# A change to a kernel

A Trainium2 kernel in raw Bass. Each change is traced through the code before it is run; then its result is given, and at the end why.

## The inputs

From the reference program:

~~~python
kernel_name = 'mk_adaln_d2_jaxref_r8_0090d8'
~~~

The reference program's inputs, by name, type and shape:

~~~text
L0_attn_x: float32 [8, 512, 256]
L0_attn_Wq: float32 [16, 256, 16]
L0_attn_bq: float32 [16, 16]
L0_attn_Wk: float32 [4, 256, 16]
L0_attn_bk: float32 [4, 16]
L0_attn_Wv: float32 [4, 256, 16]
L0_attn_bv: float32 [4, 16]
L0_ffn_gate_w: float32 [64, 256]
L0_ffn_gate_bias: float32 [64]
L0_ffn_w_up_shared: float32 [256, 512]
L0_ffn_w_down_shared: float32 [512, 256]
L0_ffn_w1_experts: float32 [64, 256, 128]
L0_ffn_w2_experts: float32 [64, 128, 256]
L0_c: float32 [8, 256]
L0_wmod: float32 [256, 1536]
L1_attn_Wq: float32 [256, 256]
L1_attn_Wk: float32 [64, 256]
L1_attn_Wv: float32 [64, 256]
L1_attn_memory: float32 [64, 64]
L1_attn_memory_norm: float32 [64, 1]
L1_attn_memory_weight: float32 [1]
L1_ffn_router_w: float32 [32, 256]
L1_ffn_e_bias: float32 [32]
L1_ffn_W_gate: float32 [32, 256, 128]
L1_ffn_W_up: float32 [32, 256, 128]
L1_ffn_W_down: float32 [32, 128, 256]
L1_ffn_shared_gate: float32 [256, 256]
L1_ffn_shared_up: float32 [256, 256]
L1_ffn_shared_down: float32 [256, 256]
L1_c: float32 [8, 256]
L1_wmod: float32 [256, 1536]
~~~

## The kernel

This version passes the check below. Parts that the changes do not touch are left out, as marked.

~~~python
from contextlib import ExitStack
import numpy as np
import concourse.bass as bass
from concourse import mybir
F32 = mybir.dt.float32
BF16 = mybir.dt.bfloat16
I32 = mybir.dt.int32
ALU = mybir.AluOpType
ACT = mybir.ActivationFunctionType
AX = mybir.AxisListType
P = 128
B, S, C = 8, 512, 256
T = B * S
NT = T // P
QB = S // P
CC = C // P
NEG = -1.0e30
EPS = 1e-5
VW = 32
MROW = 96
KROWS = MROW + 3
NBUF = 4
PAIRS6 = [(0, 0), (0, 1), (1, 0), (1, 1), (0, 2), (2, 0)]
PAIRS9 = PAIRS6 + [(1, 2), (2, 1), (2, 2)]
ATT = [dict(g=4, d=16, pairs=PAIRS6, causal=True, scale=0.25),
# ... lines 26 to 30 left out
    def __init__(self, engine, sem, base=0):
        self.engine, self.sem, self.base, self.n = engine, sem, base, 0
# ... lines 33 to 36 left out
def setup(nc, mem, A):
    sb, d = mem.sb, mem.dram
    mem.ident = sb("ident", [P, P], F32)
    mem.identb = sb("identb", [P, P], BF16)
    mem.mask_q = sb("mask_q", [P, P], BF16)
    mem.mask_k = sb("mask_k", [P, P], BF16)
    mem.before = sb("before", [P, P], BF16)
    mem.onesb = sb("onesb", [P, P], BF16)
    mem.modT = sb("modT", [P, 2, 6 * CC, B], F32)
    mem.wq0 = sb("wq0", [P, CC, C], F32)
    mem.wk0 = sb("wk0", [P, CC, 64], F32)
    mem.wv0 = sb("wv0", [P, CC, 64], F32)
    mem.bq0 = sb("bq0", [P, CC], F32)
    mem.bk0 = sb("bk0", [64, 1], F32)
    mem.bv0 = sb("bv0", [P, 64], F32)
    mem.gbias = [sb("gbias0", [P, 64], F32), sb("gbias1", [P, 32], F32)]
    mem.wmem = sb("wmem", [P, 2], F32)
    mem.memr = sb("memr", [P, 2, 65], F32)
    turned = [("gwT", A["L0_ffn_gate_w"], 64), ("wqT", A["L1_attn_Wq"], 256), ("wkT", A["L1_attn_Wk"], 64),
# ... lines 56 to 59 left out
        mem.named[name] = sb(name, [P, CC, rows], F32)
    blocks = [(name, src, r, min(P, rows - r)) for name, src, rows in turned for r in range(0, rows, P)]
    NBK = len(blocks)
    mem.mod_d = d("mod_d", [2, B, 6 * C], F32)
# ... lines 64 to 207 left out
def prime(nc, sems):
    with nc.Block() as block:
        @block.gpsimd
        def _(pool):
            for sem in sems:
                nc.gpsimd.sem_inc(sem, 1)
def projections(nc, mem, l, x_src):
    a = ATT[l]
    G, D, R = a["g"], a["d"], len(a["pairs"])
# ... lines 217 to 221 left out
    with ExitStack() as c:
        def sb(n, s, t):
            return c.enter_context(nc.sbuf_tensor(f"{n}_a{l}", s, t))
        def sem(n):
            return mem.sem(f"a{l}_{n}")
# ... lines 227 to 247 left out
        x_in, var_ok, rstd_ok, xn_ok, turned, h_ok = (sem(n) for n in ("x_in", "var", "rstd", "xn", "turned", "h"))
        proj, q_full, part1, rest1, part2, part3 = (sem(n) for n in ("proj", "full", "p1", "r1", "p2", "p3"))
        v_ok, stored, own, low_ok, exp_ok, elu_ok, mem_ps, mem_ok, vset, st2 = (
            sem(n) for n in ("v", "stored", "own", "low", "exp", "elu", "memps", "mem", "vset", "pst"))
# ... lines 252 to 268 left out
        def _(v):
# ... lines 270 to 272 left out
            V.memset(vs[:, :, :, D:D + 1], 1.0).then_inc(vset, 1)
            v.wait_ge(vset, 2)
            with V.Fori(0, B) as b:
# ... lines 276 to 286 left out
                v.wait_ge(turned, b * CC + 1)
                for i in range(QB):
                    V.tensor_scalar(xn[:, i, :], x4[:, i, :], mv[:, i, 0:1], rstd[:, i:i + 1],
# ... lines 290 to 296 stand in the diff
                    n = P if m < 2 else GD
                    v.wait_ge(part1, b * 3 + m + 1)
                    V.tensor_tensor(rest[0:n, m, :], full[0:n, m, :], parts[0:n, m, 0, :], ALU.subtract).then_inc(rest1, 1)
                v.wait_ge(proj, b * 4 + 4 + 1)
                v.wait_ge(stored, b * 16 * NST + 1)
                o = vs[:, :, :, 0:D]
                i = ps_v[:, 0:QB * GD].rearrange("p (i g d) -> p i g d", g=G, d=D)
# ... lines 304 to 308 left out
                last.then_inc(v_ok, 1)
                for m in range(3):
                    n = P if m < 2 else GD
                    v.wait_ge(part2, b * 3 + m + 1)
                    V.tensor_tensor(parts[0:n, m, 2, :], rest[0:n, m, :], parts[0:n, m, 1, :], ALU.subtract).then_inc(part3, 1)
                if l == 1:
# ... lines 315 to 318 left out
                    V.tensor_scalar(elu[:, :, :], elu[:, :, :], -1.0, None, ALU.add).then_inc(elu_ok, 1)
                    for m in range(CC):
                        v.wait_ge(mem_ps, b * CC + m + 1)
                        for h in range(2):
# ... lines 323 to 329 stand in the diff
                                last = V.scalar_tensor_tensor(
                                    out=amem[:, i, qn * 64:(qn + 1) * 64], in0=ps_m[:, i // 2, i % 2, 65 * h:65 * h + 64],
                                    scalar=mem.wmem[:, 0:1], in1=rden[:, i, h:h + 1].to_broadcast([P, 64]),
                                    op0=ALU.mult, op1=ALU.mult)
                        last.then_inc(mem_ok, 1)
        @block.scalar
        def _(s):
            with nc.scalar.Fori(0, B) as b:
                s.wait_ge(stored, b * 16 * NST + 1)
                s.wait_ge(part3, b * 3 + 1)
# ... lines 340 to 352 stand in the diff
                    s.wait_ge(rest1, b * 3 + m + 1)
                    nc.scalar.activation(parts[0:n, m, 1, :], rest[0:n, m, :], ACT.Copy).then_inc(part2, 1)
                if l == 1:
                    s.wait_ge(low_ok, b + 1)
# ... lines 357 to 363 stand in the diff
                            n = 2 * m + half_m
                            dst = q_stack[bass.ds(b, 1), :, r * D:(r + 1) * D, :, :]
# ... lines 366 to 370 left out
                    s.dma_start(k_stack[bass.ds(b, 1), :, r * D:(r + 1) * D, :].rearrange("b g d s -> (b g) d s"),
                                parts[0:GD, 2, kp, :]).then_inc(stored, 16)
                s.dma_start(v_blocks[bass.ds(b, 1)].rearrange("b g p i w -> (b p) i g w"), vs[:, :, :, :]).then_inc(stored, 16)
                if l == 1:
                    s.wait_ge(mem_ok, b * 4 + 4 + 1)
# ... lines 376 to 378 left out
        def _(t):
            with nc.tensor.Fori(0, B) as b:
                t.wait_ge(xn_ok, b * QB + QB + 1)
                t.wait_ge(h_ok, b * CC + 1)
                for cc in range(CC):
                    for i in range(QB):
                        last = nc.tensor.transpose(ps_t[:, cc, i * P:(i + 1) * P], xn[:, i, cc * P:(cc + 1) * P], mem.ident[:, :])
                    last.then_inc(turned, 1)
                t.wait_ge(h_ok, b * CC + CC + 1)
                t.wait_ge(q_full, b * 3 + 1)
                t.wait_ge(v_ok, b + 1)
                for m in range(3):
# ... lines 391 to 394 left out
                    last.then_inc(proj, 1)
                for i in range(QB):
                    for cc in range(CC):
                        last = nc.tensor.matmul(ps_v[:, i * GD:(i + 1) * GD], hT[:, cc, i * P:(i + 1) * P], wv[:, cc, :],
# ... lines 399 to 405 stand in the diff
                            last = nc.tensor.matmul(ps_m[:, i // 2, i % 2, 0:130], elu[:, m, i * P:(i + 1) * P],
                                                    mem.memr[:, :, :].rearrange("p a n -> p (a n)"), start=True, stop=True)
                        last.then_inc(mem_ps, 1)
def attention(nc, mem, l):
    a = ATT[l]
    G, D, R, causal, scale = a["g"], a["d"], len(a["pairs"]), a["causal"], a["scale"]
    RD, U, NI = R * D, B * G, B * G // NBUF
# ... lines 413 to 416 left out
    with ExitStack() as c:
        def sb(n, s, t):
            return c.enter_context(nc.sbuf_tensor(f"{n}_b{l}", s, t))
        def sem(n):
            return mem.sem(f"b{l}_{n}")
        qs = [sb(f"qs{k}", [P, 4, S], BF16) for k in range(NBUF)]
        ks = [sb(f"ks{k}", [P, S], BF16) for k in range(NBUF)]
        vb = [sb(f"vb{k}", [P, QB, VW], F32) for k in range(NBUF)]
        pt = sb("pt", [P, 2, 4, S], F32)
        negmax = sb("negmax", [P, 2, 4, QB], F32)
        mparts = sb("mparts", [16, 3, P], BF16)
        mrest = sb("mrest", [16, P], F32)
        oT = sb("oT", [P, S], F32)
# ... lines 430 to 443 stand in the diff
            for k in range(NBUF):
                slot(k, 0, k, True, False)
            with engine.Fori(1, NI - 1) as it:
                for k in range(NBUF):
                    slot(it * NBUF + k, it, k, False, False)
            for k in range(NBUF):
                slot(U - NBUF + k, NI - 1, k, False, True)
        def ahead(it, k, n):
            return (k + n) % NBUF, it + (k + n) // NBUF
# ... lines 453 to 455 left out
        def _(sp):
            def load(u, k):
                sp.dma_start(qs[k][0:RD, :, :].rearrange("r j s -> r (j s)"), q_stack[bass.ds(u, 1)].rearrange("u r n -> (u r) n")).then_inc(ld[k], 16)
                sp.dma_start(ks[k][0:RD, :], k_stack[bass.ds(u, 1)].rearrange("u r n -> (u r) n")).then_inc(ld[k], 16)
                sp.dma_start(vb[k][:, :, :].rearrange("p i w -> p (i w)"), v_blocks[bass.ds(u, 1)].rearrange("u r n -> (u r) n")).then_inc(ld[k], 16)
            def max_rows(k):
                for p in range(3):
                    sp.dma_start(qs[k][MROW + p:MROW + p + 1, :, :].rearrange("a j (i q) -> a (j i) q", q=P),
                                 mparts[:, p, :]).then_inc(mrow[k], 16)
            def store(u, k):
                sp.dma_start(out_d[bass.ds(u, 1)].rearrange("u p n -> (u p) n"),
                             o_out[:, k % 2].rearrange("p i j d -> p (i j d)")).then_inc(o_stored[k % 2], 16)
# ... lines 468 to 488 stand in the diff
        @block.gpsimd
        def _(pool):
            for k in range(NBUF):
                nc.gpsimd.memset(qs[k][:, :, :], 0.0).then_inc(cleared, 1)
                nc.gpsimd.memset(ks[k][:, :], 0.0).then_inc(cleared, 1)
            pool.wait_ge(cleared, 2 * NBUF)
            for k in range(NBUF):
# ... lines 496 to 501 stand in the diff
                    lo, hi = cols(s)
                    if not (first and k == 0 and s < 2):
                        sc.wait_ge(pv_done, g - 1)
                    for pair in range(2):
# ... lines 506 to 587 stand in the diff
                for j in range(4):
# ... lines 589 to 629 stand in the diff
            slots(nc.tensor, slot)
            turn_out(U - 1)
def after_attention(nc, mem, l, x_src):
    G, D = ATT[l]["g"], ATT[l]["d"]
    E = MOE[l]["e"]
    HC = 4 if l == 0 else 2
    router = mem.named["gwT"] if l == 0 else mem.named["rwT"]
    with ExitStack() as c:
        def sb(n, s, t):
            return c.enter_context(nc.sbuf_tensor(f"{n}_c{l}", s, t))
        def sem(n):
            return mem.sem(f"c{l}_{n}")
# ... lines 642 to 646 left out
        t4 = sb("t4", [P, QB, C], F32)
# ... lines 648 to 668 left out
        (x_in, rows_in, w_in, own, x1_ok, var_ok, rstd_ok, xn_ok, turned, h_ok, hrow_ok, logit, ex_ok, score_ok,
         hid_ps, act_ok, hid_ok, down_ps, base_ok, h_st, base_st, init) = (
            sem(n) for n in ("x", "rows", "w", "own", "x1", "var", "rstd", "xn", "turned", "h", "hrow", "logit",
# ... lines 672 to 677 left out
        def _(sp):
# ... lines 679 to 681 left out
            with nc.sync.Fori(0, B) as b:
                sp.wait_ge(x1_ok, b + 1)
# ... lines 684 to 689 left out
                sp.wait_ge(base_ok, b + 1)
# ... lines 691 to 693 left out
        def _(pool):
            g = nc.gpsimd
            g.memset(half[:, :], -0.5).then_inc(init, 1)
            pool.wait_ge(init, 1)
            with g.Fori(0, B) as b:
# ... lines 699 to 703 left out
                g.tensor_tensor(hrows[:, :, :], xn[:, :, :], rows[:, 1, :].unsqueeze(1).to_broadcast([P, QB, C]), ALU.mult).then_inc(hrow_ok, 1)
                pool.wait_ge(hrow_ok, b * 2 + 1 + 1)
                g.tensor_tensor(hrows[:, :, :], hrows[:, :, :], rows[:, 0, :].unsqueeze(1).to_broadcast([P, QB, C]), ALU.add).then_inc(hrow_ok, 1)
        @block.vector
        def _(v):
            V = nc.vector
            with V.Fori(0, B) as b:
                do = Chain(v, own, b * K_OWN)
                v.wait_ge(base_ok, b + 1)
                v.wait_ge(x_in, (b + 1) * 16 * NL)
                if l == 0:
                    for i in range(QB):
                        last = V.tensor_tensor(t4[:, i, :].rearrange("p (g n) -> p g n", g=G), att[:, :, i, :],
                                               gate[:, :].rearrange("p (g n) -> p g n", g=G), ALU.mult)
                    do(last)
                else:
                    do(V.tensor_scalar(att[:, :, :, :], att[:, :, :, :], mem.wmem[:, 1:2], None, ALU.mult))
                    for i in range(QB):
                        last = V.tensor_tensor(t4[:, i, :].rearrange("p (j g d) -> p j g d", j=4, g=G),
                                               att[:, :, i, :].rearrange("p g (j d) -> p j g d", j=4),
                                               amem[:, i, :].rearrange("p (j g d) -> p j g d", j=4, g=G), ALU.add)
# ... lines 725 to 731 stand in the diff
                V.memset(mark[:, :], 0.0)
# ... lines 733 to 738 left out
                for i in range(QB):
                    V.tensor_scalar(xn[:, i, :], x1[:, i, :], mv[:, i, 0:1], rstd[:, i:i + 1],
                                    ALU.subtract, ALU.mult).then_inc(xn_ok, 1)
                for cc in range(CC):
# ... lines 743 to 749 stand in the diff
                    for h in range(HC):
# ... lines 751 to 757 stand in the diff
                    V.tensor_tensor(hid[:, :, :], hid[:, :, :], ps_u[:, 2:4, :], ALU.mult).then_inc(hid_ok, 1)
# ... lines 759 to 761 left out
                do(V.tensor_tensor(t4[:, :, :], ps_t[:, :, :].rearrange("p a (i c) -> p (a i) c", c=C),
                                   rows[:, 2, :].unsqueeze(1).to_broadcast([P, QB, C]), ALU.mult))
                V.tensor_tensor(base[:, :, :], t4[:, :, :], x1[:, :, :], ALU.add).then_inc(base_ok, 1)
                assert do.n == K_OWN
        @block.scalar
        def _(s):
            A = nc.scalar.activation
            with nc.scalar.Fori(0, B) as b:
                s.wait_ge(logit, b + 1)
                s.wait_ge(score_ok, b + 1)
                A(ex[:, :, :], ps_l[:, 0:QB * E].rearrange("p (i e) -> p i e", e=E), ACT.Exp, scale=-1.0).then_inc(ex_ok, 1)
                if l == 0:
                    s.wait_ge(hid_ok, b * HC + 1)
                    for h in range(HC):
                        s.wait_ge(hid_ps, b * HC + h + 1)
                        A(sig[:, h, :], ps_u[:, h, :], ACT.Relu).then_inc(act_ok, 1)
                else:
                    s.wait_ge(hid_ok, b + 1)
                    s.wait_ge(hid_ps, b * HC + HC)
# ... lines 781 to 787 stand in the diff
        @block.tensor
        def _(t):
            mm = nc.tensor.matmul
            if l == 0:
                t.wait_ge(w_in, 32)
            with nc.tensor.Fori(0, B) as b:
                t.wait_ge(base_ok, b + 1)
                t.wait_ge(xn_ok, b * QB + QB)
                for cc in range(CC):
                    for i in range(QB):
                        last = nc.tensor.transpose(ps_t[:, cc, i * P:(i + 1) * P], xn[:, i, cc * P:(cc + 1) * P], mem.ident[:, :])
                    last.then_inc(turned, 1)
                t.wait_ge(h_ok, b * CC + CC)
                t.wait_ge(ex_ok, b + 1)
# ... lines 802 to 805 left out
                t.wait_ge(act_ok, (b * HC if l == 0 else b) + 1)
# ... lines 807 to 818 left out
def routing(nc, mem, l):
    m = MOE[l]
    E, N, K, GS = m["e"], m["n"], m["k"], m["e"] // m["n"]
    with ExitStack() as c:
        def sb(n, s, t=F32):
            return c.enter_context(nc.sbuf_tensor(f"{n}_d{l}", s, t))
        def sem(n):
            return mem.sem(f"d{l}_{n}")
        biased = sb("biased", [P, NT, E])
        hi = [sb(f"hi{k}", [P, NT * N, GS // 2]) for k in range(2)]
        lo = [sb(f"lo{k}", [P, NT * N, GS // 2]) for k in range(2)]
# ... lines 830 to 853 left out
        own, init, picked, counted, listed, eid_ok, eid_st = (sem(n) for n in ("own", "init", "picked", "counted", "listed", "eid", "eidst"))
# ... lines 855 to 858 left out
        def _(pool):
            g = nc.gpsimd
            g.memset(lower[:, :, :], 1.0).then_inc(init, 1)
            pool.wait_ge(init, 1)
            g.affine_select(out=lower[:, :, :], in_=lower[:, :, :], compare_op=ALU.is_gt, fill=0.0, base=0,
                            pattern=[[1, N], [-1, N]], channel_multiplier=0).then_inc(init, 1)
            g.iota(tix[:, :], pattern=[[P, 2]], base=0, channel_multiplier=1, allow_small_or_imprecise_dtypes=True).then_inc(init, 1)
            g.iota(ebase[:, 0, :], pattern=[[m["cap"] or 0, E]], base=0, channel_multiplier=0, allow_small_or_imprecise_dtypes=True).then_inc(init, 1)
# ... lines 867 to 889 left out
        def _(v):
# ... lines 891 to 893 left out
            sc = mem.scores[:, :, 0:E]
# ... lines 895 to 1004 left out
def experts_any(nc, mem):
    TL, E = MOE[0]["tiles"], MOE[0]["e"]
    assert TL % 4 == 0
    with ExitStack() as c:
        def sb(n, s, t=F32):
            return c.enter_context(nc.sbuf_tensor(f"{n}_e0", s, t))
        def sem(n):
            return mem.sem(f"e0_{n}")
# ... lines 1013 to 1020 left out
        ps_x = c.enter_context(nc.psum_tensor("ps_x_e0", [P, 2, 512], F32))
        ps_h = c.enter_context(nc.psum_tensor("ps_h_e0", [P, 2, 512], F32))
        ps_r = c.enter_context(nc.psum_tensor("ps_r_e0", [P, 2, 512], F32))
        ps_y = c.enter_context(nc.psum_tensor("ps_y_e0", [P, 2, 512], F32))
        x_in = [sem(f"x{k}") for k in range(4)]
# ... lines 1026 to 1032 stand in the diff
        w1_d = mem.A["L0_ffn_w1_experts"].rearrange("e (c p) i -> p e c i", p=P)
        w2_d = mem.A["L0_ffn_w2_experts"].rearrange("e i c -> i e c")
        def slots(engine, slot):
            for k in range(4):
                slot(k, 0, k)
            with engine.Fori(1, TL // 4) as it:
                for k in range(4):
                    slot(it * 4 + k, it, k)
# ... lines 1041 to 1045 left out
        def _(sp):
# ... lines 1047 to 1055 left out
            def slot(s, it, k):
                if stage(s, 0) and (not isinstance(s, int) or s + 3 < TL):
                    if not (isinstance(s, int) and s < 1):
# ... lines 1059 to 1065 stand in the diff
            with nc.sync.Fori(1, TL // 4 - 1) as it:
                for k in range(4):
                    slot(it * 4 + k, it, k)
            for k in range(7):
                slot(TL - 4 + k, TL // 4 - 1 + k // 4, k % 4)
            for k in range(4):
                sp.wait_ge(y_st[k], 16 * (TL // 4) + 1)
        @block.tensor
        def _(t):
            mm = nc.tensor.matmul
            t.wait_ge(t_in, 16)
            t.wait_ge(w_in, 16 * 3 * (E // 8))
            def slot(s, it, k):
                if stage(s, 3):
                    n = s - 3
# ... lines 1081 to 1087 stand in the diff
                    q = (k - 2) % 2
                    t.wait_ge(r_ok, s - 1)
                    nc.tensor.transpose(ps_r[:, q, 0:P], r[:, q, :], mem.ident[:, :]).then_inc(r_turned, 1)
                if stage(s, 1):
                    e = nc.tensor.value_load(table[0:1, bass.ds(s - 1, 1)], min_val=0, max_val=E - 1)
                    q = (k - 1) % 2
                    t.wait_ge(xT_ok, s)
                    for cc in range(CC):
                        last = mm(ps_h[:, q, 0:P], xT[:, q, cc * P:(cc + 1) * P], w1[:, bass.ds(e, 1), cc, :].rearrange("p e c -> p (e c)"),
                                  start=(cc == 0), stop=(cc == CC - 1))
                    last.then_inc(h_ps, 1)
                if stage(s, 0):
                    t.wait_ge(x_in[k], it * 16 + 16)
                    for cc in range(CC):
                        last = nc.tensor.transpose(ps_x[:, k % 2, cc * P:(cc + 1) * P], xin[:, k, cc * P:(cc + 1) * P], mem.ident[:, :])
                    last.then_inc(x_turned, 1)
            slots(nc.tensor, slot)
        @block.vector
        def _(v):
            V = nc.vector
            def slot(s, it, k):
                if stage(s, 3):
                    v.wait_ge(y_ps, s - 2)
                    if not (isinstance(s, int) and s - 3 < 4):
                        v.wait_ge(y_st[(k - 3) % 4], (it - (1 if k < 3 else 0)) * 16 + 1)
                    V.tensor_copy(y[:, (k - 3) % 4, :], ps_y[:, (k - 3) % 2, 0:C]).then_inc(y_ok, 1)
                if stage(s, 0):
                    v.wait_ge(x_turned, s + 1)
                    if not (isinstance(s, int) and s < 2):
                        v.wait_ge(h_ps, s - 1)
                    V.tensor_copy(xT[:, k % 2, :], ps_x[:, k % 2, 0:C]).then_inc(xT_ok, 1)
# ... lines 1119 to 1121 left out
            def slot(s, it, k):
                if stage(s, 2):
                    q = (k - 2) % 2
                    a.wait_ge(r_turned, s - 1)
                    if not (isinstance(s, int) and s - 2 < 2):
                        a.wait_ge(y_ps, s - 3)
                    nc.scalar.activation(aT[:, q, :], ps_r[:, q, 0:P], ACT.Square).then_inc(aT_ok, 1)
                if stage(s, 1):
                    q = (k - 1) % 2
                    a.wait_ge(h_ps, s)
                    if not (isinstance(s, int) and s - 1 < 2):
                        a.wait_ge(r_turned, s - 2)
                    nc.scalar.activation(r[:, q, :], ps_h[:, q, 0:P], ACT.Relu).then_inc(r_ok, 1)
            slots(nc.scalar, slot)
def experts_capped(nc, mem):
    E, CAP = MOE[1]["e"], MOE[1]["cap"]
    R2 = CAP - P
    with ExitStack() as c:
        def sb(n, s, t=F32):
            return c.enter_context(nc.sbuf_tensor(f"{n}_e1", s, t))
        def sem(n):
            return mem.sem(f"e1_{n}")
        NB = 4
# ... lines 1145 to 1157 left out
        y_st = [sem(f"yst{k}") for k in range(2)]
        own, x_turned, xT_ok, g_ps, sig_ok, a_ok, y_ps, y_ok = (sem(n) for n in ("own", "xturn", "xT", "g", "sig", "a", "yps", "y"))
# ... lines 1160 to 1162 left out
        A = mem.A
        def slots(engine, slot, lead=0):
# ... lines 1165 to 1183 left out
            def slot(s, it, k):
                if not isinstance(s, int) or s + 2 < E:
                    if not (isinstance(s, int) and s < 2):
                        sp.wait_ge(y_ps, s - 1)
                    load(s + 2, (k + 2) % 4)
            slots(nc.sync, slot)
        @block.tensor
        def _(t):
            mm = nc.tensor.matmul
            def slot(s, it, k):
                if stage(s, 2):
                    q, b = k % 2, (k - 2) % 4
                    t.wait_ge(a_ok, s - 1)
                    if not (isinstance(s, int) and s - 2 < 2):
                        t.wait_ge(y_ok, s - 3)
                    mm(ps_y[:, q, 0:C], aT[:, q, 0:P], wd[:, b, :], start=True, stop=True)
                    mm(ps_y[0:R2, q, C:2 * C], aT[:, q, P:CAP], wd[:, b, :], start=True, stop=True, skip_group_check=True).then_inc(y_ps, 1)
                if stage(s, 1):
                    q, b = (k - 1) % 2, (k - 1) % 4
                    t.wait_ge(xT_ok, s)
                    for n in range(2):
                        for cc in range(CC):
                            last = mm(ps_g[:, q, n * CAP:(n + 1) * CAP], wgu[:, b, n, cc, :], xT[:, q, cc, :], start=(cc == 0), stop=(cc == CC - 1))
                    last.then_inc(g_ps, 1)
                if stage(s, 0):
                    q = k % 2
                    t.wait_ge(ld[k], it * 80 + 80)
                    for cc in range(CC):
                        nc.tensor.transpose(ps_x[:, q, cc * CAP:cc * CAP + P], xa[:, k, cc * P:(cc + 1) * P], mem.ident[:, :])
                        last = nc.tensor.transpose(ps_x[:, q, cc * CAP + P:(cc + 1) * CAP], xb[0:R2, k, cc * P:(cc + 1) * P], mem.ident[0:R2, 0:R2])
                    last.then_inc(x_turned, 1)
# ... lines 1215 to 1218 left out
            def slot(s, it, k):
                if stage(s, 0):
                    v.wait_ge(x_turned, s + 1)
                    if not (isinstance(s, int) and s < 2):
                        v.wait_ge(g_ps, s - 1)
                    V.tensor_copy(xT[:, k % 2, :, :], ps_x[:, k % 2, 0:CC * CAP].rearrange("p (c n) -> p c n", n=CAP)).then_inc(xT_ok, 1)
                if stage(s, 1):
                    q = (k - 1) % 2
                    n = s - 1
                    v.wait_ge(sig_ok, s)
                    do = Chain(v, own, n * 3)
                    do(V.tensor_scalar(sig[:, :], sig[:, :], 1.0, None, ALU.add))
                    do(V.reciprocal(sig[:, :], sig[:, :]))
                    do(V.tensor_tensor(gu[:, :], ps_g[:, q, 0:CAP], sig[:, :], ALU.mult))
                    if not (isinstance(s, int) and n < 2):
                        v.wait_ge(y_ps, s - 2)
                    V.tensor_tensor(aT[:, q, :], gu[:, :], ps_g[:, q, CAP:2 * CAP], ALU.mult).then_inc(a_ok, 1)
# ... lines 1236 to 1238 left out
            def slot(s, it, k):
                if stage(s, 2):
                    q = k % 2
                    a.wait_ge(y_ps, s - 1)
                    if not (isinstance(s, int) and s - 2 < 2):
                        a.wait_ge(y_st[q], (it * 2 + k // 2 - 1) * 32)
                    nc.scalar.activation(y[:, q, 0, :], ps_y[:, q, 0:C], ACT.Copy)
                    nc.scalar.activation(y[0:R2, q, 1, :], ps_y[0:R2, q, C:2 * C], ACT.Copy).then_inc(y_ok, 1)
                    a.wait_ge(y_ok, s - 1)
                    a.dma_start(ys[bass.ds(s - 2, 1), 0:P].rearrange("e r c -> (e r) c"), y[:, q, 0, :]).then_inc(y_st[q], 16)
                    a.dma_start(ys[bass.ds(s - 2, 1), P:CAP].rearrange("e r c -> (e r) c"), y[0:R2, q, 1, :]).then_inc(y_st[q], 16)
                if stage(s, 1):
                    q = (k - 1) % 2
                    a.wait_ge(g_ps, s)
                    if not (isinstance(s, int) and s - 1 < 1):
                        a.wait_ge(a_ok, s - 1)
                    nc.scalar.activation(sig[:, :], ps_g[:, q, 0:CAP], ACT.Exp, scale=-1.0).then_inc(sig_ok, 1)
# ... lines 1256 to 1258 left out
def combine(nc, mem, l, dst):
    K = MOE[l]["k"]
    with ExitStack() as c:
        def sb(n, s, t=F32):
            return c.enter_context(nc.sbuf_tensor(f"{n}_f{l}", s, t))
        def sem(n):
            return mem.sem(f"f{l}_{n}")
        NB = 4
# ... lines 1267 to 1273 left out
        st = [sem(f"st{k}") for k in range(NB)]
        own, done, gates = sem("own"), sem("done"), sem("gates")
# ... lines 1276 to 1318 left out
def clear_slots(nc, mem):
    with ExitStack() as c:
        zero = c.enter_context(nc.sbuf_tensor("zero", [P, 16 * C], F32))
        cleared = mem.sem("z_cleared")
# ... lines 1323 to 1335 left out
class Memory:
# ... lines 1337 to 1340 left out
    def sem(self, name):
        self.sems.append(self.nc.alloc_semaphore(name))
        return self.sems[-1]
# ... lines 1344 to 1351 left out
        mem = Memory(nc, ctx)
        mem.A = A
        mem.q_stack = [mem.dram(f"q_stack{l}", [B, a["g"], len(a["pairs"]) * a["d"], 4, S], BF16) for l, a in enumerate(ATT)]
        mem.k_stack = [mem.dram(f"k_stack{l}", [B, a["g"], len(a["pairs"]) * a["d"], S], BF16) for l, a in enumerate(ATT)]
        mem.v_blocks = [mem.dram(f"v_blocks{l}", [B, a["g"], P, QB, VW], F32) for l, a in enumerate(ATT)]
        mem.att_d = [mem.dram(f"att_d{l}", [B, a["g"], P, QB * 4 * a["d"]], F32) for l, a in enumerate(ATT)]
        mem.amem_d = mem.dram("amem_d", [B, S, C], F32)
        mem.h_d = mem.dram("h_d", [B, S, C], F32)
        mem.base_d = mem.dram("base_d", [B, S, C], F32)
        mem.x2_d = mem.dram("x2_d", [B, S, C], F32)
        mem.xs_d = mem.dram("xs_d", [SLOTS[0] + 1, C], F32)
        mem.ys_d = mem.dram("ys_d", [SLOTS[0] + 1, C], F32)
        mem.eid_d = mem.dram("eid_d", [MOE[0]["tiles"]], I32)
        mem.scores = mem.sb("scores", [P, NT, 64], F32)
        mem.wk = mem.sb("wk", [P, NT, 8], F32)
        mem.gidx = mem.sb("gidx", [P, NT, 8], I32)
        mem.zeroed = ctx.enter_context(nc.semaphore("zeroed"))
        mem.zero_count = 16 * (SLOTS[0] // (16 * P) + 2)
# ... lines 1370 to 1384 left out
def kernel(**inputs):
# ... lines 1386 to 1391 left out
    for name, value in inputs.items():
        a = _np.ascontiguousarray(value)
        arrays[f"in_{name}"] = a
        A[name] = nc.dram_tensor(f"in_{name}", a.shape, _mybir.dt.from_np(a.dtype), kind="ExternalInput").ap()
# ... lines 1396 to 1399 left out
~~~

## The check

Each version is built for the chip and then run in the instruction-level simulator with its race detector on. The run must end, and the outputs must be finite and agree with the reference within bounds. A version can fail by a data race, a semaphore race, a deadlock, NaN or inf, wrong values, a read of memory that it has not written, or a refusal by the build. The simulator fills memory that was never written with NaN and refuses most reads of bytes that still belong to an earlier tile.

## Change 1, to the kernel above

~~~diff
--- before.py
+++ after.py
@@ -290,7 +290,7 @@
                                     ALU.subtract, ALU.mult).then_inc(xn_ok, 1)
                 v.wait_ge(proj, b * 4 + 1)
                 for cc in range(CC):
-                    v.wait_ge(turned, b * CC + cc + 1 + 1)
+                    v.wait_ge(turned, b * CC + cc + 2)
                     V.tensor_scalar(hT[:, cc, :], ps_t[:, cc, :], mem.modT[:, l, 2 + cc, bass.ds(b, 1)],
                                     mem.modT[:, l, 0 + cc, bass.ds(b, 1)], ALU.mult, ALU.add).then_inc(h_ok, 1)
                 for m in range(3):
@@ -323,7 +323,7 @@
                             den = ps_m[:, :, :, :].rearrange("p a i n -> p (a i) n")[:, :, 65 * h + 64]
                             last = V.reciprocal(rden[:, :, h], den)
                         last.then_inc(mem_ok, 1)
-                        v.wait_ge(mem_ok, b * 4 + 2 * m + 1 + 1)
+                        v.wait_ge(mem_ok, b * 4 + 2 * m + 2)
                         for i in range(QB):
                             for h in range(2):
                                 qn = 2 * m + h
@@ -340,13 +340,13 @@
                 s.wait_ge(elu_ok, b * l + 1)
                 for m in range(3):
                     n = P if m < 2 else GD
-                    s.wait_ge(proj, b * 4 + m + 1 + 1)
+                    s.wait_ge(proj, b * 4 + m + 2)
                     bias = (mem.bq0[:, m:m + 1] if m < 2 else mem.bk0[:, :]) if l == 0 else 0.0
                     if l == 0:
                         nc.scalar.activation(full[0:n, m, :], ps_q[0:n, m, :], ACT.Identity, bias=bias).then_inc(q_full, 1)
                     else:
                         nc.scalar.activation(full[0:n, m, :], ps_q[0:n, m, :], ACT.Copy).then_inc(q_full, 1)
-                    s.wait_ge(q_full, b * 3 + m + 1 + 1)
+                    s.wait_ge(q_full, b * 3 + m + 2)
                     nc.scalar.activation(parts[0:n, m, 0, :], full[0:n, m, :], ACT.Copy).then_inc(part1, 1)
                 for m in range(3):
                     n = P if m < 2 else GD
@@ -357,7 +357,7 @@
                     nc.scalar.activation(low[:, :, :], low[:, :, :], ACT.Exp).then_inc(exp_ok, 1)
                 s.wait_ge(part2, b * 3 + 3)
                 s.wait_ge(part3, b * 3 + 3 + 1)
-                s.wait_ge(v_ok, b + 1 + 1)
+                s.wait_ge(v_ok, b + 2)
                 for r, (qp, kp) in enumerate(a["pairs"]):
                     for m in range(CC):
                         for half_m in range(2):
@@ -399,7 +399,7 @@
                                                 start=(cc == 0), stop=(cc == CC - 1))
                 last.then_inc(proj, 1)
                 if l == 1:
-                    t.wait_ge(elu_ok, b + 1 + 1)
+                    t.wait_ge(elu_ok, b + 2)
                     for m in range(CC):
                         t.wait_ge(mem_ok, b * 4 + 2 * m + 1)
                         for i in range(QB):
@@ -430,14 +430,18 @@
         rsum = sb("rsum", [P, QB, 4], F32)
         o_out = sb("o_out", [P, 2, QB, 4, D], F32)
         st = c.enter_context(nc.psum_tensor(f"st_b{l}", [P, 4, 512], F32))
-        mx = c.enter_context(nc.psum_tensor(f"mx_b{l}", [P, 2, 512], F32))
+        side = c.enter_context(nc.psum_tensor(f"side_b{l}", [P, 3, 512], F32))
         pv = c.enter_context(nc.psum_tensor(f"pv_b{l}", [P, 512], F32))
-        turn = c.enter_context(nc.psum_tensor(f"turn_b{l}", [P, 512], F32))
         ld = [sem(f"loaded{k}") for k in range(NBUF)]
         mrow = [sem(f"mrow{k}") for k in range(NBUF)]
-        mx_done, reduced, st_done, exp_done, pv_done = (sem(n) for n in ("mx", "red", "st", "exp", "pv"))
-        m_turned, m_ready, own, evac, o_turned, o_ready_pre, o_ready, init, cleared = (
-            sem(n) for n in ("mT", "mready", "own", "evac", "oT", "rsum", "oready", "init", "cleared"))
+        mx_done, items, st_done, exp_done, pv_done = (sem(n) for n in ("mx", "items", "st", "exp", "pv"))
+        m_turned, own, evac, o_turned, quotients, init, cleared = (
+            sem(n) for n in ("mT", "own", "evac", "oT", "rsum", "init", "cleared"))
+        ITEMS, TURN_MAX, TURN_OUT = 18, 4, 13
+        def item(u, pos):
+            return (u + 2) * ITEMS + pos
+        def score_pos(s, j):
+            return s * 4 + j + (1 if s > 0 else 0) + (1 if s > 2 else 0)
         o_stored = [sem(f"ostored{k}") for k in range(2)]
         block = c.enter_context(nc.Block())
         def slots(engine, slot):
@@ -468,21 +472,21 @@
             sp.wait_ge(init, NBUF)
             for k in range(NBUF):
                 load(k, k)
-            sp.wait_ge(m_ready, 1)
+            sp.wait_ge(items, item(-1, TURN_MAX) + 1)
             max_rows(0)
             def slot(u, it, k, first, last):
                 k1, _ = ahead(it, k, 1)
                 if not (last and k == NBUF - 1):
-                    sp.wait_ge(m_ready, u + 2)
+                    sp.wait_ge(items, item(u, TURN_MAX) + 1)
                     max_rows(k1)
                 if not (first and k == 0):
-                    sp.wait_ge(o_ready, u)
+                    sp.wait_ge(items, item(u, TURN_OUT) + 1)
                     store(u - 1, (k - 1) % NBUF)
                 if not last:
                     sp.wait_ge(pv_done, u * QB + QB)
                     load(u + NBUF, k)
             slots(nc.sync, slot)
-            sp.wait_ge(o_ready, U)
+            sp.wait_ge(items, item(U, TURN_OUT) + 1)
             store(U - 1, NBUF - 1)
             for k in range(2):
                 sp.wait_ge(o_stored[k], 8 * U)
@@ -496,6 +500,11 @@
                 nc.gpsimd.memset(ks[k][96:128, :], 1.0).then_inc(init, 1)
         @block.scalar
         def _(sc):
+            def evacuate(u, fresh):
+                sc.wait_ge(pv_done, u * QB + QB)
+                if not fresh:
+                    sc.wait_ge(o_turned, u)
+                nc.scalar.activation(oT[:, :], pv[:, :], ACT.Copy).then_inc(evac, 1)
             def slot(u, it, k, first, last):
                 for s in range(QB):
                     g = u * QB + s
@@ -506,82 +515,88 @@
                         sc.wait_ge(st_done, g * 2 + pair + 1)
                         nc.scalar.activation(pt[:, s % 2, 2 * pair:2 * pair + 2, lo:hi], st[:, 2 * pair:2 * pair + 2, lo:hi],
                                              ACT.Exp, scale=scale).then_inc(exp_done, 1)
+                    if s == 0 and not (first and k == 0):
+                        evacuate(u - 1, first and k == 1)
             slots(nc.scalar, slot)
+            evacuate(U - 1, False)
         @block.vector
         def _(v):
             V = nc.vector
-            def reduce_max(vu, k, s):
+            def reduce_max(vu, k, s, j):
                 w = (s + 1) * P if causal else S
-                for j in range(4):
-                    n = vu * 16 + s * 4 + j
-                    v.wait_ge(mx_done, n + 1)
-                    V.tensor_reduce(negmax[:, k % 2, j, s:s + 1], mx[:, j % 2, 0:w], axis=AX.X, op=ALU.max, negate=True).then_inc(reduced, 1)
-            def split_max(u, it, k, never_sent):
+                v.wait_ge(mx_done, vu * 16 + s * 4 + j + 1)
+                V.tensor_reduce(negmax[:, k % 2, j, s:s + 1], side[:, score_pos(s, j) % 3, 0:w],
+                                axis=AX.X, op=ALU.max, negate=True).then_inc(items, 1)
+            def split_max(u, it, k, fresh):
+                m = side[0:16, TURN_MAX % 3, 0:P]
                 v.wait_ge(m_turned, u + 1)
-                if not never_sent:
+                if not fresh:
                     kp, ip = (k - 1) % NBUF, it - (1 if k == 0 else 0)
                     v.wait_ge(mrow[kp], ip * 48 + 48)
                 do = Chain(v, own, u * 3)
-                do(V.tensor_copy(mparts[:, 0, :], turn[0:16, 0:P]))
-                do(V.tensor_tensor(mrest[:, :], turn[0:16, 0:P], mparts[:, 0, :], ALU.subtract))
+                do(V.tensor_copy(mparts[:, 0, :], m))
+                do(V.tensor_tensor(mrest[:, :], m, mparts[:, 0, :], ALU.subtract))
                 do(V.tensor_copy(mparts[:, 1, :], mrest[:, :]))
-                V.tensor_tensor(mparts[:, 2, :], mrest[:, :], mparts[:, 1, :], ALU.subtract).then_inc(m_ready, 1)
-            def evacuate(u):
-                v.wait_ge(pv_done, u * QB + QB)
-                V.tensor_copy(oT[:, :], pv[:, :]).then_inc(evac, 1)
+                V.tensor_tensor(mparts[:, 2, :], mrest[:, :], mparts[:, 1, :], ALU.subtract).then_inc(items, 1)
             def finish(u, it, k, early):
                 v.wait_ge(o_turned, u + 1)
                 if not early:
                     v.wait_ge(o_stored[k % 2], it * 32 + 16 * (k // 2))
-                t4 = turn[:, :].rearrange("p (i j w) -> p i j w", i=QB, w=VW)
-                V.reciprocal(rsum[:, :, :], t4[:, :, :, D]).then_inc(o_ready_pre, 1)
-                v.wait_ge(o_ready_pre, u + 1)
+                t4 = side[:, TURN_OUT % 3, :].rearrange("p (i j w) -> p i j w", i=QB, w=VW)
+                V.reciprocal(rsum[:, :, :], t4[:, :, :, D]).then_inc(quotients, 1)
+                v.wait_ge(quotients, u + 1)
                 V.tensor_tensor(o_out[:, k % 2], t4[:, :, :, 0:D],
-                                rsum[:, :, :].unsqueeze(3).to_broadcast([P, QB, 4, D]), ALU.mult).then_inc(o_ready, 1)
-            for vu in range(2):
-                for s in range(QB):
-                    reduce_max(vu, vu, s)
-                if vu == 0:
-                    split_max(0, 0, 0, True)
-            def slot(u, it, k, first, last):
+                                rsum[:, :, :].unsqueeze(3).to_broadcast([P, QB, 4, D]), ALU.mult).then_inc(items, 1)
+            def none(n, count=1):
+                v.wait_ge(items, n)
+                V.sem_inc(items, count)
+            def slot(u, it, k, first, last, lead=False):
                 k1, i1 = ahead(it, k, 1)
                 k2, i2 = ahead(it, k, 2)
                 for s in range(QB):
-                    if s == 0 and not (first and k == 0):
-                        evacuate(u - 1)
                     if not (last and k >= NBUF - 2):
-                        reduce_max(u + 2, k2, s)
-                    if s == 0 and not (last and k == NBUF - 1):
-                        split_max(u + 1, i1, k1, False)
-                    if s == 2 and not (first and k == 0):
-                        finish(u - 1, it - (1 if k == 0 else 0), (k - 1) % NBUF, first and k < 3)
+                        for j in range(4):
+                            reduce_max(u + 2, k2, s, j)
+                    else:
+                        none(item(u, score_pos(s, 0)), 4)
+                    if s == 0:
+                        if (lead and u == -2) or (last and k == NBUF - 1):
+                            none(item(u, TURN_MAX))
+                        else:
+                            split_max(u + 1, 0 if lead else i1, 0 if lead else k1, lead)
+                    if s == 2:
+                        if lead or (first and k == 0):
+                            none(item(u, TURN_OUT))
+                        else:
+                            finish(u - 1, it - (1 if k == 0 else 0), (k - 1) % NBUF, first and k < 3)
+            for u in (-2, -1):
+                slot(u, 0, u % NBUF, False, False, True)
             slots(V, slot)
-            evacuate(U - 1)
+            none(item(U, 0), TURN_OUT)
             finish(U - 1, NI - 1, NBUF - 1, False)
         @block.tensor
         def _(t):
             mm = nc.tensor.matmul
-            def max_scores(vu, k, s, static):
+            def max_scores(vu, k, s, j, static):
                 w = (s + 1) * P if causal else S
-                for j in range(4):
-                    n = vu * 16 + s * 4 + j
-                    if not (static and n < 2):
-                        t.wait_ge(reduced, n - 1)
-                    last = mm(mx[:, j % 2, 0:w], qs[k][0:MROW, j, s * P:(s + 1) * P], ks[k][0:MROW, 0:w], start=True, stop=not causal)
-                    if causal:
-                        last = mm(mx[:, j % 2, s * P:w], mem.identb[:, :], mem.mask_q[:, :], start=False, stop=True)
-                    last.then_inc(mx_done, 1)
-            def key_scores(u, k, s, static):
+                n = item(vu - 2, score_pos(s, j))
+                if not (static and n < 3):
+                    t.wait_ge(items, n - 2)
+                bank = score_pos(s, j) % 3
+                last = mm(side[:, bank, 0:w], qs[k][0:MROW, j, s * P:(s + 1) * P], ks[k][0:MROW, 0:w], start=True, stop=not causal)
+                if causal:
+                    last = mm(side[:, bank, s * P:w], mem.identb[:, :], mem.mask_q[:, :], start=False, stop=True)
+                last.then_inc(mx_done, 1)
+            def key_scores(u, k, s, pair, static):
                 lo, hi = cols(s)
                 g = u * QB + s
-                for pair in range(2):
-                    if not (static and g < 1):
-                        t.wait_ge(exp_done, g * 2 + pair - 1)
-                    for j in (2 * pair, 2 * pair + 1):
-                        last = mm(st[:, j, lo:hi], ks[k][0:KROWS, s * P:(s + 1) * P], qs[k][0:KROWS, j, lo:hi], start=True, stop=not causal)
-                        if causal:
-                            last = mm(st[:, j, lo:lo + P], mem.identb[:, :], mem.mask_k[:, :], start=False, stop=True)
-                    last.then_inc(st_done, 1)
+                if not (static and g < 1):
+                    t.wait_ge(exp_done, g * 2 + pair - 1)
+                for j in (2 * pair, 2 * pair + 1):
+                    last = mm(st[:, j, lo:hi], ks[k][0:KROWS, s * P:(s + 1) * P], qs[k][0:KROWS, j, lo:hi], start=True, stop=not causal)
+                    if causal:
+                        last = mm(st[:, j, lo:lo + P], mem.identb[:, :], mem.mask_k[:, :], start=False, stop=True)
+                last.then_inc(st_done, 1)
             def values(u, k, s):
                 lo, hi = cols(s)
                 t.wait_ge(exp_done, u * 2 * QB + 2 * s + 2)
@@ -589,41 +604,50 @@
                     last = mm(pv[32 * j:32 * j + VW, lo:hi], vb[k][:, s, :], pt[:, s % 2, j, lo:hi], start=(s == 0), stop=(s == QB - 1))
                 last.then_inc(pv_done, 1)
             def turn_max(u, k):
-                t.wait_ge(reduced, u * 16 + 16)
-                nc.tensor.transpose(turn[0:16, 0:P], negmax[:, k % 2].rearrange("p j s -> p (j s)"), mem.ident[:, :]).then_inc(m_turned, 1)
+                t.wait_ge(items, item(u - 1, TURN_MAX) - 2)
+                nc.tensor.transpose(side[0:16, TURN_MAX % 3, 0:P], negmax[:, k % 2].rearrange("p j s -> p (j s)"),
+                                    mem.ident[:, :]).then_inc(m_turned, 1)
             def turn_out(u):
                 t.wait_ge(evac, u + 1)
-                t.wait_ge(m_ready, u + 3) if not (isinstance(u, int) and u + 3 > U) else t.wait_ge(m_ready, U)
+                t.wait_ge(items, item(u + 1, TURN_OUT) - 2)
                 for i in range(QB):
-                    last = nc.tensor.transpose(turn[:, i * P:(i + 1) * P], oT[:, i * P:(i + 1) * P], mem.ident[:, :])
+                    last = nc.tensor.transpose(side[:, TURN_OUT % 3, i * P:(i + 1) * P], oT[:, i * P:(i + 1) * P], mem.ident[:, :])
                 last.then_inc(o_turned, 1)
             for vu in range(2):
                 t.wait_ge(ld[vu], 48)
                 for s in range(QB):
-                    max_scores(vu, vu, s, True)
-                if vu == 0:
-                    turn_max(0, 0)
+                    for j in range(4):
+                        max_scores(vu, vu, s, j, True)
+                    if vu == 1 and s == 0:
+                        turn_max(0, 0)
             t.wait_ge(mrow[0], 48)
-            key_scores(0, 0, 0, True)
+            for pair in range(2):
+                key_scores(0, 0, 0, pair, True)
             def slot(u, it, k, first, last):
                 k1, i1 = ahead(it, k, 1)
                 k2, i2 = ahead(it, k, 2)
+                ahead_max = not (last and k >= NBUF - 2)
+                ahead_keys = not (last and k == NBUF - 1)
                 for s in range(QB):
-                    if not (last and k >= NBUF - 2):
+                    if ahead_max:
                         if s == 0:
                             t.wait_ge(ld[k2], i2 * 48 + 48)
-                        max_scores(u + 2, k2, s, False)
-                    if s < QB - 1:
-                        key_scores(u, k, s + 1, False)
-                    elif not (last and k == NBUF - 1):
+                        max_scores(u + 2, k2, s, 0, False)
+                    if s == QB - 1 and ahead_keys:
                         t.wait_ge(mrow[k1], i1 * 48 + 48)
-                        key_scores(u + 1, k1, 0, False)
+                    for pair in range(2):
+                        if s < QB - 1:
+                            key_scores(u, k, s + 1, pair, False)
+                        elif ahead_keys:
+                            key_scores(u + 1, k1, 0, pair, False)
+                        if ahead_max:
+                            max_scores(u + 2, k2, s, 1 + pair, False)
                     if s == 0 and not (first and k == 0):
                         t.wait_ge(evac, u)
                     values(u, k, s)
+                    if ahead_max:
+                        max_scores(u + 2, k2, s, 3, False)
                     if s == 0 and not (last and k == NBUF - 1):
-                        if not (first and k == 0):
-                            t.wait_ge(o_ready, u - 1) if not (first and k == 1) else None
                         turn_max(u + 1, k1)
                     if s == 2 and not (first and k == 0):
                         turn_out(u - 1)
@@ -725,7 +749,7 @@
                     do(last)
                     do(V.tensor_tensor(t4[:, :, :], t4[:, :, :], gate[:, :].unsqueeze(1).to_broadcast([P, QB, C]), ALU.mult))
                 V.tensor_tensor(x1[:, :, :], x4[:, :, :], t4[:, :, :], ALU.add).then_inc(x1_ok, 1)
-                v.wait_ge(x1_ok, b + 1 + 1)
+                v.wait_ge(x1_ok, b + 2)
                 for i in range(QB):
                     last = V.bn_stats(stats[:, i, :], x1[:, i, :])
                 do(last)
@@ -743,7 +767,7 @@
                     v.wait_ge(turned, b * CC + cc + 1)
                     V.tensor_scalar(hT[:, cc, :], ps_t[:, cc, :], mem.modT[:, l, 8 + cc, bass.ds(b, 1)],
                                     mem.modT[:, l, 6 + cc, bass.ds(b, 1)], ALU.mult, ALU.add).then_inc(h_ok, 1)
-                v.wait_ge(ex_ok, b + 1 + 1)
+                v.wait_ge(ex_ok, b + 2)
                 do(V.tensor_scalar(ex[:, :, :], ex[:, :, :], 1.0, None, ALU.add))
                 V.reciprocal(mem.scores[:, bass.ds(b * QB, QB), 0:E], ex[:, :, :]).then_inc(score_ok, 1)
                 if l == 0:
@@ -751,7 +775,7 @@
                         v.wait_ge(act_ok, b * HC + h + 1 + 1)
                         V.tensor_tensor(hid[:, h, :], sig[:, h, :], sig[:, h, :], ALU.mult).then_inc(hid_ok, 1)
                 else:
-                    v.wait_ge(act_ok, b + 1 + 1)
+                    v.wait_ge(act_ok, b + 2)
                     do(V.tensor_scalar(sig[:, :, :], sig[:, :, :], 1.0, None, ALU.add))
                     do(V.reciprocal(sig[:, :, :], sig[:, :, :]))
                     do(V.tensor_tensor(hid[:, :, :], ps_u[:, 0:2, :], sig[:, :, :], ALU.mult))
@@ -781,7 +805,7 @@
                     A(sig[:, :, :], ps_u[:, 0:2, :], ACT.Exp, scale=-1.0).then_inc(act_ok, 1)
                 s.wait_ge(hrow_ok, b * 2 + 2 + 1)
                 s.dma_start(mem.h_d[bass.ds(b, 1)].rearrange("b (i p) c -> (b p) i c", p=P), hrows[:, :, :]).then_inc(h_st, 16)
-                s.wait_ge(base_ok, b + 1 + 1)
+                s.wait_ge(base_ok, b + 2)
                 s.dma_start(mem.base_d[bass.ds(b, 1)].rearrange("b (i p) c -> (b p) i c", p=P), base[:, :, :]).then_inc(base_st, 16)
             s.wait_ge(h_st, 16 * B + 1)
             s.wait_ge(base_st, 16 * B + 1)
@@ -1026,7 +1050,7 @@
         y_st = [sem(f"yst{k}") for k in range(4)]
         w_in, t_in, x_turned, xT_ok, h_ps, r_ok, r_turned, aT_ok, y_ps, y_ok = (
             sem(n) for n in ("w", "t", "xturn", "xT", "h", "r", "rturn", "aT", "yps", "y"))
-        prime(nc, y_st)
+        prime(nc, y_st + [y_ok])
         block = c.enter_context(nc.Block())
         xs = mem.xs_d[1:1 + TL * P, :].rearrange("(t p) c -> t p c", p=P)
         ys = mem.ys_d[1:1 + TL * P, :].rearrange("(t p) c -> t p c", p=P)
@@ -1059,7 +1083,7 @@
                         sp.wait_ge(x_turned, s)
                     load(s + 3, (k + 3) % 4)
                 if stage(s, 3):
-                    sp.wait_ge(y_ok, s - 2)
+                    sp.wait_ge(y_ok, s - 2 + 1)
                     sp.dma_start(ys[bass.ds(s - 3, 1)].rearrange("t p c -> (t p) c"), y[:, (k - 3) % 4, :]).then_inc(y_st[(k - 3) % 4], 16)
             for k in range(4):
                 slot(k, 0, k)
@@ -1081,7 +1105,7 @@
                     e = nc.tensor.value_load(table[0:1, bass.ds(n, 1)], min_val=0, max_val=E - 1)
                     t.wait_ge(aT_ok, s - 2)
                     if not (isinstance(s, int) and n < 2):
-                        t.wait_ge(y_ok, s - 4)
+                        t.wait_ge(y_ok, s - 4 + 1)
                     q = (k - 3) % 2
                     mm(ps_y[:, q, 0:C], aT[:, q, :], w2[:, bass.ds(e, 1), :].rearrange("p e c -> p (e c)"), start=True, stop=True).then_inc(y_ps, 1)
                 if stage(s, 2):
~~~

### Trace

1. Hunks in order.
- Lines 290 to 399 and 725 to 781: `+ 1 + 1` becomes `+ 2` on `turned`, `mem_ok`, `proj`, `q_full`, `v_ok`, `elu_ok`, `x1_ok`, `ex_ok`, `act_ok`, `base_ok`.
- Allocation: `mx` (2 banks) and `turn` (1 bank) become `side` (3 banks). `items` replaces `reduced`, `m_ready` and `o_ready`; `quotients` replaces `o_ready_pre`.
- Sync: waits move to `items`.
- Scalar: gains `evacuate` (`pv` to `oT`, increments `evac`).
- Vector: `side` banks, `none()`, lead slots u = -2, -1.
- Tensor: interleaved `max_scores` and `key_scores`; new waits in `turn_max` and `turn_out`; the `o_ready` wait is removed.
- `experts_any`: `y_ok` primed, two waits raised by 1.

2. The `+ 2` hunks give the same integers. PSUM in `attention` is 4 + 3 + 1 = 8 banks, as was 4 + 2 + 1 + 1. ScalarE may read PSUM, so `activation(oT, pv, Copy)` is legal.

3. Numbering. `item(u, pos) = (u+2)*18 + pos`. `score_pos`: s=0 gives 0..3, s=1 gives 5..8, s=2 gives 9..12, s=3 gives 14..17; 4 is `TURN_MAX`, 13 is `TURN_OUT`. As 18 is a multiple of 3, item n uses bank n % 3; both turns use bank 1. Vector increments `items` once per position, in position order, so the count is n+1 after item n. U = 32 for l=0.

4. Bank reuse. `max_scores` for item n waits `items >= n - 2`, so item n-3, the bank's last reader, is complete. Item 3 waits 1; item 5 waits 3; item 36 (slot 0) waits 34. `turn_max` writes item 4's bank after item 1; `turn_out` writes item 13's bank after item 10. Item 7 waits on `split_max`, whose increment sits on its last instruction, which follows the `m` reads through the `Chain`. Item 16 waits on `finish`, whose increment is on the last reader of `t4`. Vector reads wait on `mx_done`, `m_turned` and `o_turned`. Banks are closed.

5. `none()`. It waits for `items >= n` before `sem_inc`, so the sequencer increment cannot pass an unfinished reduce. Slot -2: `none(4)`, `none(13)`. Slot 30: `none(576, 4)`, then `split_max(31)` gives 581, `none(581, 4)`, `none(585, 4)`, `finish(29)` gives 590, `none(590, 4)` gives 594. After slot 31 the count is 612; `none(item(32,0)=612, 13)` gives 625, `finish(31)` gives 626, and sync waits `item(32,13)+1 = 626`. `turn_out(31)` waits `item(32,13)-2 = 623`, inside the jump of 13 but met by that single increment alone. Counts agree.

6. Scalar `evacuate(u)`. Write of `oT` waits `o_turned >= u`, so `turn_out(u-1)` has read it; `fresh` skips this only for u=0. Read of `pv` waits `pv_done >= 4u+4`; `values(u+1, 0)` waits `evac >= u+1`. Cycle? Scalar issues both exps of (u, s=0), needing `key_scores(u,0)` from tensor slot u-1, then evacuates u-1, needing `values(u-1,3)` and `turn_out(u-2)`, also slot u-1. Tensor slot u needs `exp_done` 8u+1 and 8u+2 for `key_scores(u,1)`, both before the evacuate. No cycle.

7. `negmax` read by `turn_max(u)`. Does its wait still cover the writers? Old line: `t.wait_ge(reduced, u * 16 + 16)`, all 16 reduces of unit u. New line: `t.wait_ge(items, item(u - 1, TURN_MAX) - 2)` = (u+1)*18 + 2. The reduces of unit u are items u*18 .. u*18+17. For u=0 the wait is 20, items 0..19 done; for u=31 it is 578 against 558..575. Covered. The parity: lead slot -2 has k=2, k2=0; slot -1 has k=3, k2=1, matching units 0 and 1.

8. `negmax` overwrite after the transpose. `turn_max(u+1)` reads `negmax[:, (u+1)%2]`; the next writer is `reduce_max(u+3)` in vector slot u+1, after `split_max(u+1)` waited `m_turned >= u+2`. In slot u, vector writes unit u+2, parity u % 2, the other half; its reader `turn_max(u)` was awaited in slot u-1. Ordered.

9. `mparts`. `split_max(u)` waits `mrow[kp] >= ip*48+48`; u=1 waits `mrow[0] >= 48`, u=4 has k1=0, i1=1, so `mrow[3] >= 48`. Sync slot u waits `item(u,4)+1`, the increment of `split_max(u+1)`; the first wait is `item(-1,4)+1 = 23`, from `split_max(0)`. The lead call passes `fresh`. `max_rows(k1)` writes `qs` rows 96..98 while `max_scores` reads `0:MROW`, disjoint; the previous reader `key_scores(u-3)` is behind `pv_done` waited before `load`. Sound.

10. `o_out`. Sync slot u waits `item(u,13)+1`, the increment of `finish(u-1)`, then stores u-1. `finish` keeps the `o_stored` wait. Previously `rsum` of the next `finish` came after tensor's waits; now `o_turned >= u+1` comes from `turn_out(u)`, which waited item 10 of slot u+1, later in count than item 13 of slot u. The chain covers the `rsum` read. `mrest` likewise: `turn_max(u+1)` waits a count beyond `split_max(u)`.

11. Tensor against vector deadlock. Tensor order per slot is positions 0,1,2,3,4(turn),5..12,13(turn),14..17, the same as vector's. At s=3 tensor issues position 14, then waits `mrow[k1]`; sync sends it after item 4 of the slot, having first passed `pv_done >= 4u` of slot u-1. Available. Sync's store waits item 13, needing `turn_out(u-1)` at s=2, before `values(u,3)`, which `load` awaits afterwards. `ld[k2]` for unit u+2 was loaded in sync slot u-2. In the prologue `turn_max(0)` follows item 21, waits 20; item 23 waits 21; item 25 waits 23, `split_max(0)`, which needs only `m_turned`. Every wait looks backward.

12. Is the meaning of each `items` count unique? Increments come from vector instructions and `sem_inc`. An instruction after `none()` issues only after the sequencer passed the `sem_inc`. The Trainium skill, "PSUM — Partial Sum Buffer", states the VectorE queue is strict FIFO, and warns that a sequencer increment is no completion signal; the wait in `none()` answers that warning. Item 4's increment follows item 3's through the `Chain` waits on later vector instructions, item 13's through `quotients`. Consecutive reduces are ordered by the queue, as `reduced` was. The body of `Chain` is left out.

13. Written-bits. Each `max_scores` group opens with `start=True` over `0:w`, setting the bits that the mask matmul adds onto at `s*P:w`; the two are adjacent on tensor, with no other write to that bank between. Reduces read only `0:w`. `pv` keeps its four quadrant groups, and interleaved matmuls go to other banks.

14. `y_ok`. Priming adds 1. Vector increments once per tile n = s-3. Sync: store of tile n needs n+1 increments = s-2, plus prime = s-1. Tensor: tile n-2 copied means s-4 increments, plus 1. For s=5: wait 2, tile 0 copied. These are the only printed waits on this `y_ok`; `experts_capped` has its own. `prime` runs in its own block before the main one. The arithmetic matches.

15. Weighing. No fault was found in the printed lines. The riskiest new access is the transposes into bank 1 of `side`, shared with score matmuls; `t.wait_ge(items, item(u + 1, TURN_OUT) - 2)` and `t.wait_ge(items, n - 2)` close it. The remaining exposure is the mixing of `V.sem_inc` with instruction increments on `items`, closed by `v.wait_ge(items, n)`. The version is expected to pass.

Verdict before the run: it passes the check (chance of passing: 77 in 100).

### Result

The version passed the check.

## Why change 1 passed

A near version failed with a semaphore race:

~~~text
SemaphoreRace: DVE (I-1540) increments semaphore 145:b0_items from 4 to 5 and is not ordered after PE (I-2309)'s wait for it >= 3, which can be met by DVE (I-1535) (incremented it to 2), DVE (I-1537) (incremented it to 3) and also by DVE (I-1535) (incremented it to 2) and this update: on hardware the wait may pass after either.
~~~

From that version to this one:

~~~diff
--- before.py
+++ after.py
@@ -548,4 +548,7 @@
                 V.tensor_tensor(o_out[:, k % 2], t4[:, :, :, 0:D],
                                 rsum[:, :, :].unsqueeze(3).to_broadcast([P, QB, 4, D]), ALU.mult).then_inc(items, 1)
+            def none(n, count=1):
+                v.wait_ge(items, n)
+                V.sem_inc(items, count)
             def slot(u, it, k, first, last, lead=False):
                 k1, i1 = ahead(it, k, 1)
@@ -556,13 +559,13 @@
                             reduce_max(u + 2, k2, s, j)
                     else:
-                        V.sem_inc(items, 4)
+                        none(item(u, score_pos(s, 0)), 4)
                     if s == 0:
                         if (lead and u == -2) or (last and k == NBUF - 1):
-                            V.sem_inc(items, 1)
+                            none(item(u, TURN_MAX))
                         else:
                             split_max(u + 1, 0 if lead else i1, 0 if lead else k1, lead)
                     if s == 2:
                         if lead or (first and k == 0):
-                            V.sem_inc(items, 1)
+                            none(item(u, TURN_OUT))
                         else:
                             finish(u - 1, it - (1 if k == 0 else 0), (k - 1) % NBUF, first and k < 3)
@@ -570,5 +573,5 @@
                 slot(u, 0, u % NBUF, False, False, True)
             slots(V, slot)
-            V.sem_inc(items, TURN_OUT)
+            none(item(U, 0), TURN_OUT)
             finish(U - 1, NI - 1, NBUF - 1, False)
         @block.tensor
~~~

The change merges `reduced`, `m_ready` and `o_ready` into one counter, `items`, whose value n must mean that items 0 to n-1 are complete. Positions without work are the weak place, and `v.wait_ge(items, n)` in `none()` holds their `V.sem_inc` back until every earlier reduce has incremented.

The rule comes from the message: an increment that a wait did not count, but that could help to meet it in place of one that it counted, must be ordered after that wait or after the increments that the wait counted. The Trainium skill, "PSUM — Partial Sum Buffer", agrees: a sequencer instruction waits only for earlier instructions to be dispatched, so its increment is no completion signal.

In the near version the bare `V.sem_inc(items, 1)` at `TURN_MAX` in lead slot u = -2 is the likely I-1540, since it takes `items` from 4 to 5. The wait for >= 3, I-2309, is likely `t.wait_ge(items, n - 2)` for n = `score_pos(1, 0)` = 5. That matmul writes bank 5 % 3 = 2, which item 2 reads. With two reduce increments plus the early `sem_inc` the count reaches 3 while the reduce of item 2 (likely I-1537) may still be reading bank 2; on a chip that would be a bank collision (not run). With `none(item(u, TURN_MAX))` the increment waits for 4 first, so only items 0 to 2 can bring the count to 3.

The trace in hindsight. Step 5 decided it: `none()` waits for `items >= n` before `sem_inc`, and step 15 named that line as closing the remaining exposure. Step 4 already had item 5 waiting for 3, the wait in the near version's message. Step 12 rested on the left-out body of `Chain`; step 4 also leaned on `Chain` for item 7. The pass settles, for the checker, that mixing `V.sem_inc` with instruction increments on `items` is accepted once guarded, including the wait for 623 inside the jump from 612 to 625.

To carry over. When a change fills empty positions of a progress semaphore with a bare `sem_inc`, check that a wait that covers the increments so far, or an explicit drain where they are that engine's own, precedes it on that engine, or that it is ordered after each wait that it could help to meet. Otherwise another engine's wait can be met while an earlier instruction is still running.
